# A change to a kernel

A Trainium2 kernel in raw Bass. Each change is traced through the code before it is run; then its result is given, and at the end why.

## The inputs

From the reference program:

~~~python
kernel_name = 'mk_decoder_postln_d1_seqx_r8_016e7c'
~~~

The reference program's inputs, by name, type and shape:

~~~text
x: float32 [16, 128, 256]
ctx_2048: float32 [16, 128, 256]
L0_attn_Wq: float32 [2048, 256]
L0_attn_Wk: float32 [2048, 256]
L0_attn_Wv: float32 [2048, 256]
L0_attn_Wa: float32 [2048, 256]
L0_attn_ba: float32 [2048]
L0_attn_Wb: float32 [16, 256]
L0_attn_bb: float32 [16]
L0_attn_Wg: float32 [2048, 256]
L0_attn_Wo: float32 [256, 2048]
L0_attn_qc_w: float32 [2048, 1, 4]
L0_attn_qc_b: float32 [2048]
L0_attn_kc_w: float32 [2048, 1, 4]
L0_attn_kc_b: float32 [2048]
L0_attn_vc_w: float32 [2048, 1, 4]
L0_attn_vc_b: float32 [2048]
L0_attn_ln_g: float32 [128]
L0_attn_ln_b: float32 [128]
L0_xattn_ssm_kernel: float32 [16, 256]
L0_xattn_D: float32 [16]
L0_ffn_gate_weight: float32 [64, 256]
L0_ffn_Wg: float32 [64, 176, 256]
L0_ffn_Wu: float32 [64, 176, 256]
L0_ffn_Wd: float32 [64, 256, 176]
L0_ffn_Sg: float32 [352, 256]
L0_ffn_Su: float32 [352, 256]
L0_ffn_Sd: float32 [256, 352]
~~~

## The kernel

This version passes the check below. Parts that the changes do not touch are left out, as marked.

~~~python
from contextlib import ExitStack
import concourse.bass as bass
import numpy as np
from concourse import mybir
FP32 = mybir.dt.float32
BF16 = mybir.dt.bfloat16
INT32 = mybir.dt.int32
UINT32 = mybir.dt.uint32
ALU = mybir.AluOpType
ACT = mybir.ActivationFunctionType
AXIS_X = mybir.AxisListType.X
P = 128
B, T, D = 16, 128, 256
# ... lines 14 to 23 left out
E, M, TOPK, GROUPS, TOPG, CAP = 64, 176, 6, 8, 3, 96
MS = 352
# ... lines 26 to 31 left out
    def sb(self, name, shape, dt=FP32):
        return self.ctx.enter_context(self.nc.sbuf_tensor(name, shape, dt))
# ... lines 34 to 45 left out
def projections(nc, xT, w_heads, waT, ba, wbT, bb_col, bb_row, a_dram, bv_dram, gram_dram, beta_dram):
# ... lines 47 to 50 left out
    K_SCALE, Q_SCALE = 1.0 / DH, float(DH) ** -0.5
    SET = 4
    SETS = H // SET
    with ExitStack() as ctx:
# ... lines 55 to 66 left out
        ones = m.sb("p1_ones", [1, P])
# ... lines 68 to 84 left out
        made = m.sem("p1_made")
# ... lines 86 to 110 left out
        def _(sp):
# ... lines 112 to 115 left out
            sp.dma_start(ba_sb[:], ba.broadcast_to([3, H * P])).then_inc(consts, DMA)
# ... lines 117 to 145 left out
        def _(pool):
            nc.gpsimd.memset(ones[:], 1.0).then_inc(made, 1)
            nc.gpsimd.memset(ones3[:], 1.0).then_inc(made, 1)
            nc.gpsimd.memset(ident[:], 0.0).then_inc(made, 1)
            pool.wait_ge(made, 3)
            nc.gpsimd.affine_select(out=ident[:], in_=ident[:], compare_op=ALU.not_equal, fill=1.0, base=0,
                                    pattern=[[-1, P]], channel_multiplier=1).then_inc(made, 1)
# ... lines 153 to 173 left out
        def _(pe):
            pe.wait_ge(consts, DMA * 5)
            pe.wait_ge(made, 4)
# ... lines 177 to 180 left out
            for b in range(B):
# ... lines 182 to 184 left out
                last = nc.tensor.matmul(ps_gram[:, 0, b * H:(b + 1) * H], ones[:], bbr_sb[:], start=False, stop=True)
# ... lines 186 to 291 left out
        def _(dve):
            dve.wait_ge(consts, DMA * 5)
            dve.wait_ge(made, 4)
            at = 0
            def then(ins):
                nonlocal at
                at += 1
                ins.then_inc(split, 1)
                dve.wait_ge(split, at)
            for part in range(3):
                if part < 2:
                    then(nc.vector.tensor_copy(ba_low[:], ba_sb[:]))
                    then(nc.vector.tensor_copy(ba_part[:], ba_low[:]))
# ... lines 305 to 308 left out
                if part == 0:
                    then(nc.vector.tensor_scalar(ba_sel[:], piece[:], mine, None, ALU.mult))
                else:
                    then(nc.vector.scalar_tensor_tensor(out=ba_sel[:], in0=piece[:], scalar=mine, in1=ba_sel[:],
                                                        op0=ALU.mult, op1=ALU.add))
                if part < 2:
                    then(nc.vector.tensor_tensor(out=ba_sb[:], in0=ba_sb[:], in1=ba_part[:], op=ALU.subtract))
            then(nc.vector.tensor_copy(ba_parts[:], ba_sel[:]))
            assert at == SPLIT, at
            dve.wait_ge(beta_sig, 2)
            def conv(hs, j, u):
# ... lines 320 to 324 left out
                for s in range(1, TAPS):
                    if s > 1:
                        dve.wait_ge(tap, at * 2 + s - 1)
                    nc.vector.scalar_tensor_tensor(
                        out=yv[:, :, s:], in0=pv[:, :, 0:T - s],
                        scalar=par[j % 2][:, kind, TAPS - 1 - s:TAPS - s],
                        in1=yv[:, :, s:], op0=ALU.mult, op1=ALU.add).then_inc(
# ... lines 332 to 356 left out
def recurrence(nc, a_dram, bv_dram, gram_dram, beta_dram, hist_dram, sums_dram, o_dram):
# ... lines 358 to 364 left out
    HALF = C // 2
# ... lines 366 to 372 left out
    PAIRS = HALF * (HALF + 1) // 2
# ... lines 374 to 381 left out
    with ExitStack() as ctx:
# ... lines 383 to 443 left out
        STEPS = sum(HALF_STEPS) + MIDDLE + 1
# ... lines 445 to 466 left out
        def _(dve):
            for g in range(GR):
                nc.vector.memset(zo[g][:], 0.0).then_inc(zo_zero, 1)
            def leaf(c, g):
                at = c * GR + g
                base = at * STEPS
                count = [0]
                def done(ins):
                    count[0] += 1
                    ins.then_inc(step_done, 1)
                    return count[0]
                def after(n):
                    if n:
                        dve.wait_ge(step_done, base + n)
                def mul(out, in0, in1):
                    return done(nc.vector.tensor_tensor(out=out, in0=in0, in1=in1, op=ALU.mult))
                def add(out, in0, in1):
                    return done(nc.vector.tensor_tensor(out=out, in0=in0, in1=in1, op=ALU.add))
                def add_scaled(acc, row, scalar):
                    return done(nc.vector.scalar_tensor_tensor(out=acc, in0=row, scalar=scalar, in1=acc,
                                                               op0=ALU.mult, op1=ALU.add))
# ... lines 488 to 495 left out
                def step(half, k, p_at, w_at, u_at):
# ... lines 497 to 500 left out
                    if k:
                        old, side = state(g, s - 1), zo[g][:, 0, s - 1, :]
                        after(p_at)
# ... lines 504 to 513 left out
                    if k:
                        after(max(w_at, u_at))
                        w_at = mul(new[:, 0:k, :], old[:, 0:k, :], dec[half][:, k:k + 1, :].broadcast_to([P, k, DH]))
                    side_at = 0
                    for r in range(k):
                        if k >= CHAINS and r % 2:
                            after(side_at)
# ... lines 521 to 524 left out
                        else:
                            after(z_at)
                            z_at = add_scaled(z, old[:, r, :], gram(half, r, s))
                    if k >= CHAINS:
                        after(max(z_at, side_at))
                        z_at = add(z, z, side)
                    after(max(z_at, w_at))
# ... lines 532 to 534 left out
                    assert base + u_at == rows_at(at, s), (u_at, rows_at(at, s) - base)
                    return p_at, w_at, u_at
                p_at = w_at = u_at = o_at = 0
                for k in range(HALF):
                    p_at, w_at, u_at = step(0, k, p_at, w_at, u_at)
                    if k % 4 == 3:
                        after(p_at)
                        if k == HALF - 1:
                            after(u_at)
# ... lines 544 to 546 left out
                        assert base + o_at == scaled_at(at, k // 4)
                after(o_at)
                for f in range(2):
                    h_at = mul(zo[g][:, f, HALF:, :], zo[g][:, f, HALF:, :], pp[:, HALF - 1:HALF, :].broadcast_to([P, HALF, DH]))
                w_at = done(nc.vector.tensor_copy(w[g][:, 0, :], pp[:, HALF - 1, :]))
                dve.wait_ge(hi_in, c * (GR * DMA) + (g + 1) * DMA)
                after(w_at)
                p_at = done(nc.vector.tensor_copy(pp[:, 0, :], dec[1][:, 0, :]))
                for k in range(1, HALF):
                    after(p_at)
                    p_at = mul(pp[:, k, :], pp[:, k - 1, :], dec[1][:, k, :])
                after(max(p_at, w_at))
                d_at = mul(zo[g][:, 0, 0, :], pp[:, HALF - 1, :], w[g][:, 0, :])
                if 0 < c < ROUNDS:
                    after(d_at)
                    dve.wait_ge(kept[g], c * 2)
                    for r0, rows in pieces(c):
                        nc.vector.tensor_tensor(out=hist[g][:, r0:r0 + rows], in0=hist[g][:, r0:r0 + rows],
                                                in1=zo[g][:, 0, 0:1, :].broadcast_to([P, rows, DH]),
                                                op=ALU.mult).then_inc(hist_done[g], 1)
                after(h_at)
                for q in range(2):
                    dve.wait_ge(x_done, at * BANKS + q + 1)
                    rows = slice(HALF + q * 4, HALF + q * 4 + 4)
                    z_at = add(zo[g][:, 0, rows, :], zo[g][:, 0, rows, :], ps_x[:, q])
                after(z_at)
# ... lines 573 to 575 left out
                for k in range(HALF):
                    p_at, w_at, u_at = step(1, k, p_at, w_at, u_at)
                    if k == 3:
                        dve.wait_ge(x_done, at * BANKS + BANKS)
                        for q in range(2):
                            rows = slice(HALF + q * 4, HALF + q * 4 + 4)
                            o_at = add(zo[g][:, 1, rows, :], zo[g][:, 1, rows, :], ps_x[:, q])
                        after(o_at)
                        dve.sem_inc(x_read, 1)
                        o_at = mul(zo[g][:, 1, HALF:, :], zo[g][:, 1, HALF:, :], pp[:])
                        assert base + o_at == scaled_at(at, 2)
                after(max(d_at, u_at))
                mul(zo[g][:, 0, 1:1 + HALF, :], w[g][:, 1:1 + HALF, :], pp[:, HALF - 1:HALF, :].broadcast_to([P, HALF, DH]))
                assert count[0] == STEPS, (count[0], STEPS)
                after(count[0])
# ... lines 591 to 597 left out
        def _(pool):
# ... lines 599 to 648 left out
            nc.gpsimd.affine_select(out=ident[:], in_=ident[:], compare_op=ALU.not_equal, fill=1.0, base=0,
                                    pattern=[[-1, P]], channel_multiplier=1).then_inc(cleared, 1)
            nc.gpsimd.affine_select(out=own_head[:], in_=own_head[:], compare_op=ALU.is_ge, fill=0.0, base=0,
                                    pattern=[[-HALF, H]], channel_multiplier=1).then_inc(cleared, 1)
            pool.wait_ge(cleared, 4)
            nc.gpsimd.affine_select(out=own_head[:], in_=own_head[:], compare_op=ALU.is_ge, fill=0.0, base=HALF - 1,
                                    pattern=[[HALF, H]], channel_multiplier=-1).then_inc(cleared, 1)
# ... lines 656 to 791 left out
        def _(act):
            act.wait_ge(cleared, CLEARED)
            def diagonals(n):
                for p in range(n * DO, (n + 1) * DO):
                    at, rest = divmod(p, 2 * PAIRS)
                    c, g = divmod(at, GR)
                    half, q = divmod(rest, PAIRS)
# ... lines 799 to 841 left out
            made = 0
            near_blocks(0)
            for at in range(LEAVES):
                units = UNITS if 0 < at <= ROUNDS * GR else 0
                b = 0
                def past(s, made):
                    half, k = divmod(s, HALF)
                    until = min((at * 2 + half) * (PAIRS // DO) + (k + 1) * (k + 2) // 2 // DO + NDO, LEAVES * 2 * PAIRS // DO)
                    for n in range(made, until):
# ... lines 851 to 853 left out
                    return max(made, until)
                if 0 < at <= (ROUNDS - 1) * GR:
                    keep(at - 1)
                for s in range(HALF):
                    made = past(s, made)
# ... lines 859 to 866 left out
                for s in range(HALF, C):
                    made = past(s, made)
# ... lines 869 to 872 left out
class Steps:
    def __init__(self, eng, sem, base):
        self.eng, self.sem, self.base, self.n = eng, sem, base, 0
    def done(self, ins):
        ins.then_inc(self.sem, 1)
        self.n += 1
        return self.n
    def after(self, n):
        self.eng.wait_ge(self.sem, self.base + n)
def moments(nc, st, stats, mean, var, tmp, width):
    me, ce, mo, co = (stats[:, :, i] for i in (1, 2, 4, 5))
    diff = st.done(nc.vector.tensor_tensor(out=tmp, in0=me, in1=mo, op=ALU.subtract))
    total = st.done(nc.vector.tensor_tensor(out=mean, in0=me, in1=mo, op=ALU.add))
    m2 = st.done(nc.vector.tensor_tensor(out=var, in0=ce, in1=co, op=ALU.add))
    st.after(diff)
    square = st.done(nc.vector.scalar_tensor_tensor(out=tmp, in0=tmp, scalar=0.25, in1=tmp, op0=ALU.mult, op1=ALU.mult))
    st.after(total)
    half = st.done(nc.vector.tensor_scalar(mean, mean, 0.5, None, ALU.mult))
    st.after(m2)
    scaled = st.done(nc.vector.tensor_scalar(var, var, 1.0 / width, EPS, ALU.mult, ALU.add))
    st.after(max(square, half, scaled))
    st.after(st.done(nc.vector.tensor_tensor(out=var, in0=var, in1=tmp, op=ALU.add)))
MOMENT_STEPS = 7
def attention_out(nc, x, xT, o_dram, wgT, woT, ln_g, ln_b, x1_dram, x1T_dram):
    PB = 2
    PAIRS = B // PB
    HEADS4 = H // 4
    with ExitStack() as ctx:
# ... lines 901 to 916 left out
        res = [m.sb(f"p3_res{b}", [T, D]) for b in range(PB)]
# ... lines 918 to 927 left out
        made = m.sem("p3_made")
# ... lines 929 to 944 left out
        STEPS = NORM_STEPS + PB * 2 + MOMENT_STEPS
# ... lines 946 to 968 left out
        def _(pool):
            nc.gpsimd.memset(ident[:], 0.0).then_inc(made, 1)
            nc.gpsimd.memset(neg_half[:], -0.5).then_inc(made, 1)
            pool.wait_ge(made, 2)
            nc.gpsimd.affine_select(out=ident[:], in_=ident[:], compare_op=ALU.not_equal, fill=1.0, base=0,
                                    pattern=[[-1, P]], channel_multiplier=1).then_inc(made, 1)
# ... lines 975 to 999 left out
        def _(pe):
            pe.wait_ge(gate_in, 2 * DMA)
            pe.wait_ge(made, 3)
# ... lines 1003 to 1092 left out
        def _(dve):
            def normalize(p, st):
                for b in range(PB):
# ... lines 1096 to 1098 left out
                    st.after(last)
                    moments(nc, st, stats[b][:], hm[b][:], hr[b][:], ht[b][:], DH)
                    dve.sem_inc(head_var, 1)
                for b in range(PB):
# ... lines 1103 to 1110 left out
                    st.after(last)
                    ins.then_inc(normed, 1)
            def residual(p, st):
                for b in range(PB):
                    dve.wait_ge(x_in[b], p * DMA + DMA)
                    dve.wait_ge(out_mm, p * PB + b + 1)
                    last = st.done(nc.vector.tensor_tensor(out=res[b][:], in0=ps_o[b][:, 0:D], in1=xr[b][:], op=ALU.add))
                for b in range(PB):
                    st.after(last - PB + 1 + b)
                    done = st.done(nc.vector.bn_stats(out=rstats[:, b, :], in_=res[b][:]))
                st.after(done)
# ... lines 1122 to 1124 left out
                for b in range(PB):
# ... lines 1126 to 1129 left out
                    nc.vector.tensor_scalar(x1[b][:], res[b][:], rm[:, b:b + 1], rr[:, b:b + 1], ALU.subtract,
# ... lines 1131 to 1147 left out
        self.rows = m.sb("p4_rows", [P, B, D])
# ... lines 1149 to 1155 left out
def long_conv(nc, carry, ctxR, kpad, dcol, x1_dram, x1T_dram, kz_dram, gwT, sguT, sdT, buf_dram, sums_dram):
    HPAIR = HK // 2
    PAIRC = HD2 * HD2
    with ExitStack() as ctx:
# ... lines 1160 to 1172 left out
        made = m.sem("p4_made")
# ... lines 1174 to 1178 left out
        rows_in, blank, late_in = m.sem("p4_rows_in"), m.sem("p4_blank"), m.sem("p4_late_in")
# ... lines 1180 to 1199 left out
        def _(pool):
            nc.gpsimd.memset(ident[:], 0.0).then_inc(made, 1)
            nc.gpsimd.memset(neg_half[:], -0.5).then_inc(made, 1)
            nc.gpsimd.iota(empty_i[:], pattern=[[0, 1]], base=TOK, channel_multiplier=1).then_inc(made, 1)
            pool.wait_ge(made, 3)
            nc.gpsimd.affine_select(out=ident[:], in_=ident[:], compare_op=ALU.not_equal, fill=1.0, base=0,
                                    pattern=[[-1, P]], channel_multiplier=1).then_inc(made, 1)
            pool.wait_ge(ctx_in, DMA)
            with pool.Fori(0, HPAIR) as hp:
                for j in range(2):
                    pool.wait_ge(head_free, hp * 2 + j + 1)
                    c0 = (hp * 2 + j) * HD2
                    for k in range(KT):
                        ck = c_sb[:, k, :, bass.ds(c0, HD2)]
                        nc.gpsimd.tensor_tensor(
                            out=prod[j][:, k].rearrange("p b (i j) -> p b i j", i=HD2),
                            in0=ck.unsqueeze(3).broadcast_to([P, B, HD2, HD2]),
                            in1=ck.unsqueeze(2).broadcast_to([P, B, HD2, HD2]), op=ALU.mult).then_inc(prod_done, 1)
# ... lines 1218 to 1239 left out
        def _(dve):
            dve.wait_ge(k_in, 2 * DMA)
            nc.vector.tensor_tensor(out=kz[:, P - 1:P], in0=kz[:, P - 1:P], in1=dk[:], op=ALU.add).then_inc(kz_add, 1)
            dve.sem_inc(bank_free, 4)
            nc.vector.memset(zeros[:], 0.0).then_inc(blank, 1)
            nc.vector.memset(empty[:], 0.0).then_inc(blank, 1)
            dve.wait_ge(blank, 2)
            dve.wait_ge(made, 3)
            nc.vector.tensor_copy(empty[:, D + E:D + E + 1].bitcast(INT32), empty_i[:]).then_inc(blank, 1)
            dve.wait_ge(x1t_in, DMA)
            with dve.Fori(0, HPAIR) as hp:
                for j in range(2):
                    for c in range(KT):
# ... lines 1253 to 1256 left out
                        nc.vector.tensor_tensor(
                            out=wy[c][:].rearrange("p b (j i) -> p b j i", j=HD2),
                            in0=ps_y[n][:].rearrange("p a (b j i) -> p (a b) j i", j=HD2, i=HD2),
                            in1=stream.unsqueeze(2).broadcast_to([P, B, HD2, HD2]), op=ALU.mult).then_inc(bank_free, 1)
                        dve.wait_ge(bank_free, hp * 4 + n + 5)
                        nc.vector.tensor_reduce(out=xa[:, c, :, bass.ds((hp * 2 + j) * HD2, HD2)],
                                                in_=wy[c][:].rearrange("p b (j i) -> p b j i", j=HD2),
                                                axis=AXIS_X, op=ALU.add).then_inc(summed, 1)
        @block.scalar
        def _(act):
            act.wait_ge(x1t_in, DMA)
            act.wait_ge(blank, 3)
            act.dma_start(buf_dram.rearrange("(e p) n -> p e n", p=CAP),
                          empty[:].unsqueeze(1).broadcast_to([CAP, E, ROW])).then_inc(zeroed, DMA)
            for j in range(SUMS):
                act.dma_start(sums_dram[j][TOK:TOK + CAP, :], zeros[0:CAP, :]).then_inc(zeroed, DMA)
                if j:
                    act.dma_start(sums_dram[j][0:TOK, :].rearrange("(i p) n -> p i n", p=P),
                                  zeros[:].unsqueeze(1).broadcast_to([P, TOK // P, D])).then_inc(zeroed, DMA)
# ... lines 1276 to 1281 left out
def experts(nc, carry, spent, spent_later, wguT, wdT, buf_dram, sums_dram, out):
    free = iter(spent + spent_later)
    NT = TOK // P
    MH = M // 2
    SM = MS // MH
    MAIN, TAIL = M - P // 2, P // 2
    WROW = KT * 2 * M + D
    NPRE, NW, XPRE, NX, NY = 10, 16, 8, 12, 6
    KEPT = 16384.0
    with ExitStack() as outer:
        m = Pool(nc, outer)
        over_t = m.sb("p5_over_t", [E, TOK])
        last_e = m.sb("p5_last_e", [E, D])
        w = [m.sb(f"p5_w{i}", [P, WROW]) for i in range(NPRE)]
        wt = [m.sb(f"p5_wt{i}", [TAIL, D]) for i in range(NPRE)]
        xe = [m.sb(f"p5_xe{i}", [CAP, ROW]) for i in range(XPRE)]
        w_in = [m.sem(f"p5_w_in{i}", next(free)) for i in range(NPRE)]
        xe_in = [m.sem(f"p5_xe_in{i}", next(free)) for i in range(XPRE)]
        ident, neg_half = carry.ident, carry.neg_half
        with ExitStack() as ctx:
            m = Pool(nc, ctx)
            xa, res, shared, gw, sgu, sd = carry.streams, carry.rows, carry.streams, carry.gw, carry.sgu, carry.sd
            xT = m.sb("p5_xT", [P, KT, TOK])
            acc = m.sb("p5_acc", [P, NT, ROW])
            rows, score, token = acc[:, :, 0:D], acc[:, :, D:D + E], acc[:, :, D + E:D + E + 1]
# ... lines 1307 to 1323 stand in the diff
            sg = [m.sb(f"p5_sg{i}", [MH, 512]) for i in range(2)]
            gx = [m.sb(f"p5_gx{i}", [MH, 512]) for i in range(2)]
            ux = [m.sb(f"p5_ux{i}", [MH, 512]) for i in range(2)]
            hs = [m.sb(f"p5_hs{i}", [MH, SM, 512]) for i in range(2)]
            rstats = [m.sb(f"p5_xstats{i}", [P, 4, 6]) for i in range(2)]
            rm, rr, rt, shift = ([m.sb(f"p5_x{n}{i}", [P, 4]) for i in range(2)] for n in ("mean", "rstd", "tmp", "shift"))
            ps_r = m.ps("p5_ps_r", [P, NT, E])
            ps_gu = [m.ps(f"p5_ps_gu{i}", [P, 512]) for i in range(4)]
            ps_g, ps_u = [ps_gu[i][0:MH, :] for i in range(2)], [ps_gu[i + 2][0:MH, :] for i in range(2)]
            ps_d = [m.ps(f"p5_ps_d{i}", [P, 512]) for i in range(2)]
            ps_c = ps_d[1][:, 0:E]
            made = m.sem("p5_made")
            xa_turned, res_ready, normed, x2_turned, x2t_cp = (
                m.sem(f"p5_{n}") for n in ("xa_turned", "res_ready", "normed", "x2_turned", "x2t_cp"))
            row_var, row_rstd, row_shift = (m.sem(f"p5_x2_{n}") for n in ("var", "rstd", "shift"))
            logits, steps = m.sem("p5_logits"), m.sem("p5_steps")
            shifted, exped = m.sem("p5_shifted"), m.sem("p5_exped")
            selected, chosen, ranked, cnt_read = (m.sem(f"p5_{n}") for n in ("selected", "chosen", "ranked", "cnt_read"))
            slots_ready = m.sem("p5_slots_ready")
            QT = NT // 4
            MADE = 9
            up_mm, sig_done, gx_done, ux_done = (m.sem(f"p5_{n}") for n in ("up_mm", "sig_done", "gx_done", "ux_done"))
            silu_done, h_done, down_mm, down_cp = (m.sem(f"p5_{n}") for n in ("silu_done", "h_done", "down_mm", "down_cp"))
            silu_late, h_late = m.sem("p5_silu_late"), m.sem("p5_h_late")
# ... lines 1348 to 1354 stand in the diff
                sp.sem_clear(range(spent_later[0], spent_later[-1] + 1))
                for e in range(NPRE):
                    sp.dma_start(w[e][:], wguT[e]).then_inc(w_in[e], DMA)
                    sp.dma_start(wt[e][:], wdT[e]).then_inc(w_in[e], DMA)
                sp.wait_ge(base_made, 1)
                sp.dma_start(sums_dram[0][0:TOK, :].rearrange("(i p) n -> p i n", p=P), shared).then_inc(base_out, DMA)
                sp.wait_ge(sent, DMA * NT * TOPK)
                for e in range(XPRE):
                    sp.dma_start(xe[e][:], buf_dram[e * CAP:(e + 1) * CAP, :]).then_inc(xe_in[e], DMA)
                sp.wait_ge(base_out, DMA)
# ... lines 1365 to 1385 stand in the diff
                    pool.wait_ge(gx_done, n + 1)
                    nc.gpsimd.tensor_tensor(out=gx[i][:], in0=gx[i][:], in1=sg[i][:], op=ALU.mult).then_inc(silu_done, 1)
                    pool.wait_ge(silu_done, n + 1)
                    pool.wait_ge(ux_done, n + 1)
                    if q >= 2:
                        pool.wait_ge(down_mm, (q - 1) * 4)
                    nc.gpsimd.tensor_tensor(out=hs[q % 2][:, s, :], in0=gx[i][:], in1=ux[i][:], op=ALU.mult).then_inc(h_done, 1)
                for i in range(NT):
                    pool.wait_ge(slots_ready, i // QT + 1)
                    for k in range(TOPK):
                        nc.gpsimd.indirect_dma_start(
                            out=buf_dram, out_offset=bass.IndirectOffsetOnAxis(ap=target_i[:, k, i:i + 1], axis=0),
                            in_=acc[:, i, :], in_offset=None, bounds_check=SLOTS - 1, oob_is_err=False).then_inc(sent, DMA)
                pool.wait_ge(sent, DMA * NT * TOPK)
            @block.tensor
            def _(pe):
                def turn_streams(p):
                    if p >= 4:
                        pe.wait_ge(res_ready, p - 3)
                    for r in range(2):
                        for k in range(KT):
                            last = nc.tensor.transpose(ps_gu[p % 4][:, r * D + k * P:r * D + (k + 1) * P], xa[:, k, 2 * p + r, :], ident[:])
# ... lines 1408 to 1414 left out
                            last = nc.tensor.transpose(ps_d[p % 2][:, (2 * k + r) * P:(2 * k + r + 1) * P],
                                                       acc[:, 2 * p + r, k * P:(k + 1) * P], ident[:])
                    last.then_inc(x2_turned, 1)
                def gate_logits(p):
                    pe.wait_ge(x2t_cp, p + 1)
                    for i in (2 * p, 2 * p + 1):
                        for k in range(KT):
                            last = nc.tensor.matmul(ps_r[:, i, :], xT[:, k, i * P:(i + 1) * P], gw[:, k, :],
                                                    start=(k == 0), stop=(k == KT - 1))
                    last.then_inc(logits, 1)
                def up(q):
                    for s in range(SM):
                        n, i = q * SM + s, s % 2
                        if n >= 2:
                            pe.wait_ge(gx_done, n - 1)
                            pe.wait_ge(ux_done, n - 1)
                        for half, ps in ((0, ps_g), (1, ps_u)):
                            for k in range(KT):
                                last = nc.tensor.matmul(ps[i], sgu[:, k, half, s * MH:(s + 1) * MH],
                                                        xT[:, k, q * 512:(q + 1) * 512], start=(k == 0), stop=(k == KT - 1))
                        last.then_inc(up_mm, 1)
                def down(q):
# ... lines 1437 to 1443 stand in the diff
                        for s in range(SM):
                            last = nc.tensor.matmul(ps_d[t % 2][:, 0:D], hs[q % 2][:, s, t * P:(t + 1) * P], sd[:, s, :],
                                                    start=(s == 0), stop=(s == SM - 1))
                        last.then_inc(down_mm, 1)
                for p in range(4):
                    turn_streams(p)
                for p in range(8):
                    if p + 4 < 8:
                        turn_streams(p + 4)
                    turn_rows(p)
                    if p:
                        gate_logits(p - 1)
                gate_logits(7)
# ... lines 1457 to 1465 stand in the diff
                for half in halves:
# ... lines 1467 to 1477 stand in the diff
                pe.wait_ge(gx_done, 4 * SM)
                pe.wait_ge(ux_done, 4 * SM)
                for i in range(NT):
                    last = nc.tensor.transpose(ps_gu[i // 4][0:E, i % 4 * P:(i % 4 + 1) * P], over[:, i, :], ident[:])
                    if i % 4 == 3:
                        last.then_inc(down_mm, 1)
            @block.scalar
            def _(act):
                def normalise(g):
                    act.wait_ge(row_shift, g + 1)
                    for i in range(4):
                        nc.scalar.activation(acc[:, 4 * g + i, 0:D], res[:, 4 * g + i, :], ACT.Identity,
                                             bias=shift[g % 2][:, i:i + 1], scale=rr[g % 2][:, i:i + 1]).then_inc(normed, 1)
                def keep_turned(p):
                    act.wait_ge(x2_turned, p + 1)
                    nc.scalar.copy(xT[:, :, 2 * p * P:(2 * p + 2) * P],
                                   ps_d[p % 2][:].rearrange("p (k t) -> p k t", k=KT)).then_inc(x2t_cp, 1)
                def keep_up(q):
                    for s in range(SM):
                        n, i = q * SM + s, s % 2
                        act.wait_ge(up_mm, n + 1)
                        if n >= 2:
                            act.wait_ge(h_done, min(n - 1, LATE * SM))
                        if n - 1 > LATE * SM:
                            act.wait_ge(h_late, n - 1 - LATE * SM)
                        nc.scalar.activation(sg[i][:], ps_g[i], ACT.Sigmoid).then_inc(sig_done, 1)
                        nc.scalar.copy(gx[i][:], ps_g[i]).then_inc(gx_done, 1)
                        nc.scalar.copy(ux[i][:], ps_u[i]).then_inc(ux_done, 1)
                def keep_down(q):
                    for t in range(4):
                        act.wait_ge(down_mm, q * 4 + t + 1)
                        nc.scalar.copy(shared[:, q * 4 + t, :], ps_d[t % 2][:, 0:D]).then_inc(down_cp, 1)
# ... lines 1510 to 1514 left out
                nc.scalar.activation(exps, a1, ACT.Exp).then_inc(exped, 1)
# ... lines 1516 to 1523 left out
                for j in range(4):
                    act.wait_ge(down_mm, 4 * 4 + j + 1)
                    nc.scalar.copy(over_t[:, j * 512:(j + 1) * 512], ps_gu[j][0:E, :]).then_inc(down_cp, 1)
                act.wait_ge(down_cp, 4 * 4 + 4)
            @block.vector
            def _(dve):
                st = Steps(dve, steps, 0)
                tt, ts, stt = nc.vector.tensor_tensor, nc.vector.tensor_scalar, nc.vector.scalar_tensor_tensor
                def then(ins):
                    st.after(st.done(ins))
                def by_tile(ap):
                    return ap.unsqueeze(2).broadcast_to([P, NT, E])
                def shift_of(g):
                    dve.wait_ge(row_rstd, g + 1)
                    stt(out=shift[g % 2][:], in0=rm[g % 2][:], scalar=-1.0, in1=rr[g % 2][:],
                        op0=ALU.mult, op1=ALU.mult).then_inc(row_shift, 1)
                for g in range(4):
                    for p in (2 * g, 2 * g + 1):
                        dve.wait_ge(xa_turned, p + 1)
                        pair = res[:, 2 * p:2 * p + 2, :]
                        tt(out=pair, in0=ps_gu[p % 4][:].rearrange("p (r n) -> p r n", n=D), in1=pair, op=ALU.add).then_inc(res_ready, 1)
                    if g:
                        shift_of(g - 1)
                    dve.wait_ge(res_ready, 2 * g + 2)
                    for i in range(4):
                        done = st.done(nc.vector.bn_stats(out=rstats[g % 2][:, i, :], in_=res[:, 4 * g + i, :]))
                    st.after(done)
                    if g >= 2:
                        dve.wait_ge(normed, (g - 1) * 4)
                    moments(nc, st, rstats[g % 2][:], rm[g % 2][:], rr[g % 2][:], rt[g % 2][:], D)
                    dve.sem_inc(row_var, 1)
                shift_of(3)
# ... lines 1556 to 1562 stand in the diff
                dve.wait_ge(exped, 1)
# ... lines 1564 to 1602 stand in the diff
                nc.vector.tensor_copy(cnt[:], ps_c).then_inc(cnt_read, 1)
                dve.wait_ge(cnt_read, 1)
                def slots(quarter):
                    tiles = slice(quarter * QT, (quarter + 1) * QT)
                    by_expert = [P, QT, E]
                    pos, ok, end, v, o = ps_r[:, tiles, :], a1[:, tiles, :], a2[:, tiles, :], val[:, tiles, :], over[:, tiles, :]
                    st.done(ts(ok, pos, float(CAP - 1), None, ALU.is_le))
                    st.done(tt(out=end, in0=pos, in1=cnt[:].unsqueeze(1).broadcast_to(by_expert), op=ALU.is_equal))
                    then(stt(out=v, in0=pos, scalar=float(CAP), in1=slot0[:].unsqueeze(1).broadcast_to(by_expert),
                             op0=ALU.min, op1=ALU.add))
                    then(tt(out=ok, in0=ok, in1=end, op=ALU.max))
                    then(stt(out=o, in0=ok, scalar=0.0, in1=sel[:, tiles, :], op0=ALU.is_equal, op1=ALU.mult))
                    then(stt(out=v, in0=o, scalar=KEPT, in1=v, op0=ALU.mult, op1=ALU.add))
                    then(tt(out=v, in0=v, in1=sel[:, tiles, :], op=ALU.mult))
                    for k in range(TOPK):
                        hit = (a1, a2)[k % 2][:, tiles, :]
                        then(stt(out=hit, in0=rank[:, tiles, :], scalar=float(k + 1), in1=v, op0=ALU.is_equal, op1=ALU.mult))
                        last = st.done(nc.vector.tensor_reduce(out=vk[:, k, tiles], in_=hit, axis=AXIS_X, op=ALU.add))
                    st.after(last)
# ... lines 1622 to 1636 stand in the diff
                dve.wait_ge(down_cp, 4 * 4)
                tt(out=shared, in0=shared, in1=rows, op=ALU.add).then_inc(base_made, 1)
        with ExitStack() as ctx:
            m = Pool(nc, ctx)
            w = w + [m.sb(f"p5_w{i}", [P, WROW]) for i in range(NPRE, NW)]
            wt = wt + [m.sb(f"p5_wt{i}", [TAIL, D]) for i in range(NPRE, NW)]
            xe = xe + [m.sb(f"p5_xe{i}", [CAP, ROW]) for i in range(XPRE, NX)]
            xt = [m.sb(f"p5_xt{i}", [P, KT, CAP]) for i in range(4)]
            sg = [m.sb(f"p5_esg{i}", [P, 2 * CAP]) for i in range(3)]
            hh = [m.sb(f"p5_eh{i}", [MAIN, CAP]) for i in range(3)]
            ht = [m.sb(f"p5_eht{i}", [TAIL, CAP]) for i in range(3)]
            yw = [m.sb(f"p5_yw{i}", [CAP, D]) for i in range(NY)]
            lasts = m.sb("p5_lasts", [CAP, 8, D])
            ps_x = [m.ps(f"p5_ps_x{i}", [P, 2 * D]) for i in range(2)]
            ps_e = [m.ps(f"p5_ps_e{i}", [P, 2 * D]) for i in range(4)]
            ps_y = [m.ps(f"p5_ps_y{i}", [P, 2 * D]) for i in range(2)]
            w_in = w_in + [m.sem(f"p5_w_in{i}") for i in range(NPRE, NW)]
            xe_in = xe_in + [m.sem(f"p5_xe_in{i}") for i in range(XPRE, NX)]
            x_turned, xt_cp, up_mm, sig_done, gated, h_done = (
                m.sem(f"p5_e_{n}") for n in ("x_turned", "xt_cp", "up_mm", "sig_done", "gated", "h_done"))
            down_mm = m.sem("p5_e_down_mm")
            y_added = [m.sem(f"p5_y_added{i}", next(free)) for i in range(NY)]
# ... lines 1659 to 1665 left out
            def _(sp):
# ... lines 1667 to 1671 left out
                for e in range(E):
                    new = e + NW
                    if new < E:
                        sp.wait_ge(down_mm, e + 1)
# ... lines 1676 to 1689 left out
            def _(pool):
                for e in range(E):
# ... lines 1692 to 1694 left out
                    nc.gpsimd.indirect_dma_start(
                        out=sums_dram[e % SUMS],
                        out_offset=bass.IndirectOffsetOnAxis(ap=xe[e % NX][:, D + E:D + E + 1].bitcast(INT32), axis=0),
                        in_=yw[e % NY][:], in_offset=None, compute_op=ALU.add).then_inc(y_added[e % NY], DMA)
# ... lines 1699 to 1701 left out
            def _(pe):
# ... lines 1703 to 1710 left out
                def up(e):
                    wk = [w[e % NW][:, k * 2 * M:(k + 1) * 2 * M] for k in range(KT)]
                    arrived(pe, w_in, NW, e, 2 * DMA)
                    pe.wait_ge(xt_cp, e + 1)
                    if e >= 4:
                        pe.wait_ge(h_done, e - 3)
                    ps = ps_e[e % 4]
                    for k in range(KT):
                        nc.tensor.matmul(ps[:, 0:CAP], wk[k][:, 0:P], xt[e % 4][:, k, :], start=(k == 0), stop=(k == KT - 1))
                    for k in range(KT):
                        nc.tensor.matmul(ps[:, CAP:2 * CAP], wk[k][:, MAIN:M + TAIL], xt[e % 4][:, k, :], start=(k == 0), stop=(k == KT - 1))
                    for k in range(KT):
                        last = nc.tensor.matmul(ps[0:MAIN, UP], wk[k][:, M + TAIL:2 * M], xt[e % 4][:, k, :],
                                                start=(k == 0), stop=(k == KT - 1))
                    last.then_inc(up_mm, 1)
                def down(e):
                    pe.wait_ge(h_done, e + 1)
                    if e >= 2:
                        pe.wait_ge(last_cp, e - 1)
                    y = ps_y[e % 2][0:CAP, 0:D]
                    nc.tensor.matmul(y, hh[e % 3][:], w[e % NW][0:MAIN, KT * 2 * M:WROW], start=True, stop=False)
                    nc.tensor.matmul(y, ht[e % 3][:], wt[e % NW][:], start=False, stop=True).then_inc(down_mm, 1)
                for e in range(3):
                    turn(e)
                for e in range(2):
                    up(e)
                for e in range(E):
                    if e + 3 < E:
                        turn(e + 3)
                    if e + 2 < E:
                        up(e + 2)
                    down(e)
            @block.scalar
            def _(act):
# ... lines 1745 to 1749 left out
                def keep(e):
                    act.wait_ge(down_mm, e + 1)
# ... lines 1752 to 1766 left out
            def _(dve):
# ... lines 1768 to 1773 left out
                def gate(e):
# ... lines 1775 to 1778 left out
                    if e >= 3:
                        dve.wait_ge(down_mm, e - 2)
# ... lines 1781 to 1792 left out
        with ExitStack() as ctx:
# ... lines 1794 to 1825 left out
            def _(pool):
# ... lines 1827 to 1830 left out
                for n in range(NT // NG):
                    pool.wait_ge(rest_in[n], 2 * DMA)
                    nc.gpsimd.tensor_tensor(out=tiles_of(1, n), in0=tiles_of(1, n), in1=tiles_of(2, n),
                                            op=ALU.add).then_inc(rest_sum, 1)
# ... lines 1835 to 1853 left out
            def _(dve):
# ... lines 1855 to 1860 left out
                for n in range(NT // NG):
                    dve.wait_ge(first_in[n], DMA)
                    dve.wait_ge(over_mm, (n + 1) * NG)
                    for i in range(0, NG, 2):
                        pair = slice(n * NG + i, n * NG + i + 2)
                        done = st.done(nc.vector.tensor_tensor(out=part[0][:, pair, :], in0=part[0][:, pair, :],
                                                               in1=ps_o[:, pair, :], op=ALU.add))
# ... lines 1868 to 1870 left out
                    st.after(done)
                    st.after(st.done(nc.vector.tensor_tensor(out=tiles_of(0, n), in0=tiles_of(0, n), in1=tiles_of(1, n), op=ALU.add)))
                    for i in range(NG):
                        done = st.done(nc.vector.bn_stats(out=rstats[n % 2][:, i, :], in_=part[0][:, n * NG + i, :]))
                    st.after(done)
# ... lines 1876 to 1900 left out
def host_layout(i):
# ... lines 1902 to 1912 left out
    up = np.concatenate([f["Wu"][:, M - P // 2:M, :], f["Wu"][:, 0:M - P // 2, :]], 1)
    wgu = np.concatenate([f["Wg"], up], 1).reshape(E, 2 * M, KT, P).transpose(0, 3, 2, 1).reshape(E, P, -1)
# ... lines 1915 to 1938 left out
~~~

## The check

Each version is built for the chip and then run in the instruction-level simulator with its race detector on. The run must end, and the outputs must be finite and agree with the reference within bounds. A version can fail by a data race, a semaphore race, a deadlock, NaN or inf, wrong values, a read of memory that it has not written, or a refusal by the build. The simulator fills memory that was never written with NaN and refuses most reads of bytes that still belong to an earlier tile. The race detector takes semaphore waits and drains, with what follows from them, as order. Queue order serves between TensorE's matmuls and transposes, except in the row-tile case below; on another engine it does not order a compute instruction's write after an earlier compute instruction's read, whatever the distance. It also counts as data races, when nothing orders them, two engines on one PSUM bank and 32-partition quadrant, reads included; two matmuls from different row tiles of one tiling mode into one bank and quadrant; and two Pool instructions in which different Q7 cores both read or both write the same 16 partitions, the cores being counted from each operand's start partition. A wait on an engine's compute instruction covers its earlier compute instructions. Most reads of SBUF or PSUM bytes last written under another tensor's name are refused, padding included.

## Change 1, to the kernel above

~~~diff
--- before.py
+++ after.py
@@ -1307,17 +1307,22 @@
             shared = shared[:].rearrange("p k b t -> p (k b t)").rearrange("p (i n) -> p i n", n=D)
             target_i = m.sb("p5_target_i", [P, TOPK, NT], INT32)
             token_i = m.sb("p5_token_i", [P, NT], INT32)
-            ones, tri = m.sb("p5_ones", [P, P]), m.sb("p5_tri", [P, P])
+            ones, blank, tri = (m.sb(f"p5_{n}", [P, P]) for n in ("ones", "blank", "tri"))
             reset = m.sb("p5_reset", [P, NT, E])
-            reset_g = m.sb("p5_reset_g", [P, NT, GROUPS])
             slot0_i = m.sb("p5_slot0_i", [P, E], INT32)
             slot0 = m.sb("p5_slot0", [P, E])
-            exps, a1, a2, a3 = (res[:, 4 * j:4 * j + 4, :].rearrange("p a n -> p (a n)").rearrange("p (t e) -> p t e", e=E)
-                                for j in range(4))
+            SENT, TAKEN, GS = -2.0, -1.0, 2 * GROUPS - TOPG
+            exps = res[:, 0:4, :].rearrange("p a n -> p (a n)").rearrange("p (t e) -> p t e", e=E)
+            cand, rest = (res[:, j:j + 5, :].rearrange("p a n -> p (a n)")[:, 0:NT * (E + 2)].rearrange("p (t e) -> p t e", e=E + 2)
+                          for j in (4, 9))
+            a1, a2 = cand[:, :, 0:E], rest[:, :, 0:E]
             over, sel, rank, val = (m.sb(f"p5_{n}", [P, NT, E]) for n in ("over", "sel", "rank", "val"))
-            pre = m.sb("p5_pre", [P, NT + 1, E])
+            pre = m.sb("p5_pre", [P, E, NT])
+            sel_t = val[:].rearrange("p t e -> p (t e)")
+            reset_t = over[:].rearrange("p t e -> p (t e)").rearrange("p (e t) -> p e t", t=NT)
             top8 = m.sb("p5_top8", [P, NT, 8])
-            gs, g_in, g_eq, g_rank = (m.sb(f"p5_{n}", [P, NT, GROUPS]) for n in ("gs", "g_in", "g_eq", "g_rank"))
+            gs, g_rest = (m.sb(f"p5_{n}", [P, NT, GS]) for n in ("gs", "g_rest"))
+            g_in = m.sb("p5_g_in", [P, NT, GROUPS])
             t1, t2 = m.sb("p5_t1", [P, NT]), m.sb("p5_t2", [P, NT])
             cnt = m.sb("p5_cnt", [P, E])
             vk = m.sb("p5_vk", [P, TOPK, NT])
@@ -1348,7 +1353,7 @@
             sent = m.sem("p5_sent")
             over_made, base_made, base_out = m.sem("p5_over_made"), m.sem("p5_base_made"), m.sem("p5_base_out")
             block = ctx.enter_context(nc.Block())
-            LATE = 3
+            LATE = 2
             @block.sync
             def _(sp):
                 sp.sem_clear(range(spent[0], spent[-1] + 1))
@@ -1365,21 +1370,21 @@
             @block.gpsimd
             def _(pool):
                 nc.gpsimd.memset(ones[:], 1.0).then_inc(made, 1)
+                nc.gpsimd.memset(blank[:], 0.0).then_inc(made, 1)
                 nc.gpsimd.memset(reset[:], 1.0).then_inc(made, 1)
-                nc.gpsimd.memset(reset_g[:], 1.0).then_inc(made, 1)
+                nc.gpsimd.memset(reset_t, 1.0).then_inc(made, 1)
                 nc.gpsimd.iota(slot0_i[:], pattern=[[CAP, E]], base=-1, channel_multiplier=0).then_inc(made, 1)
                 nc.gpsimd.iota(token_i[:], pattern=[[P, NT]], base=0, channel_multiplier=1).then_inc(made, 1)
-                pool.wait_ge(made, 5)
-                nc.gpsimd.affine_select(out=tri[:], in_=ones[:], compare_op=ALU.is_ge, fill=0.0, base=0,
+                pool.wait_ge(made, 6)
+                nc.gpsimd.affine_select(out=tri[:], in_=blank[:], compare_op=ALU.is_ge, fill=-1.0, base=0,
                                         pattern=[[1, P]], channel_multiplier=-1).then_inc(made, 1)
-                nc.gpsimd.affine_select(out=reset_g[:], in_=reset_g[:], compare_op=ALU.not_equal, fill=0.0, base=0,
-                                        pattern=[[0, NT], [1, GROUPS]], channel_multiplier=0).then_inc(made, 1)
                 for g in range(4):
                     pool.wait_ge(row_var, g + 1)
                     nc.gpsimd.tensor_tensor(out=rr[g % 2][:], in0=rr[g % 2][:], in1=neg_half[:], op=ALU.pow).then_inc(row_rstd, 1)
                 nc.gpsimd.affine_select(out=reset[:], in_=reset[:], compare_op=ALU.not_equal, fill=0.0, base=0,
                                         pattern=[[0, NT], [1, E]], channel_multiplier=0).then_inc(made, 1)
-                nc.gpsimd.memset(pre[:, 0, :], 0.0).then_inc(made, 1)
+                nc.gpsimd.affine_select(out=reset_t, in_=reset_t, compare_op=ALU.not_equal, fill=0.0, base=0,
+                                        pattern=[[0, E], [1, NT]], channel_multiplier=0).then_inc(made, 1)
                 for n in range(LATE * SM):
                     q, s, i = n // SM, n % SM, n % 2
                     pool.wait_ge(sig_done, n + 1)
@@ -1437,7 +1442,7 @@
                     if q < LATE:
                         pe.wait_ge(h_done, (q + 1) * SM)
                     else:
-                        pe.wait_ge(h_late, SM)
+                        pe.wait_ge(h_late, (q - LATE + 1) * SM)
                     for t in range(4):
                         if q * 4 + t >= 2:
                             pe.wait_ge(down_cp, q * 4 + t - 1)
@@ -1457,9 +1462,6 @@
                 pe.wait_ge(res_ready, 8)
                 up(0)
                 up(1)
-                down(0)
-                up(2)
-                down(1)
                 pe.wait_ge(made, MADE)
                 halves = [slice(h * NT // 2, (h + 1) * NT // 2) for h in range(2)]
                 pe.wait_ge(selected, 1)
@@ -1467,11 +1469,13 @@
                     nc.tensor.matmul(ps_r[:, half, :], tri[:], sel[:, half, :], start=True, stop=False)
                 pe.wait_ge(chosen, 1)
                 for half in halves:
-                    nc.tensor.matmul(ps_r[:, half, :], ones[:], pre[:, half, :], start=False, stop=True)
-                pe.wait_ge(down_cp, 8)
-                nc.tensor.matmul(ps_c, ones[:], pre[:, NT, :], start=True, stop=True).then_inc(ranked, 1)
+                    nc.tensor.matmul(ps_r[:, half, :], ones[:], pre[:, :, half].rearrange("p e t -> p t e"), start=False, stop=True)
+                nc.tensor.matmul(ps_c, ones[:], pre[:, :, NT - 1], start=True, stop=True).then_inc(ranked, 1)
+                pe.wait_ge(cnt_read, 1)
+                down(0)
+                up(2)
+                down(1)
                 up(3)
-                pe.wait_ge(cnt_read, 1)
                 down(2)
                 down(3)
                 pe.wait_ge(over_made, 1)
@@ -1556,7 +1560,9 @@
                 then(nc.vector.memset(acc[:, :, D + E:], 0.0))
                 dve.wait_ge(made, MADE)
                 st.done(nc.vector.tensor_copy(token.bitcast(INT32), token_i[:].unsqueeze(2)))
-                then(nc.vector.tensor_copy(slot0[:], slot0_i[:]))
+                st.done(nc.vector.tensor_copy(slot0[:], slot0_i[:]))
+                st.done(nc.vector.memset(gs[:, :, GROUPS:], SENT))
+                then(nc.vector.memset(cand[:, :, E:], SENT))
                 dve.wait_ge(logits, 8)
                 then(nc.vector.tensor_reduce(out=t1[:], in_=ps_r[:], axis=AXIS_X, op=ALU.max))
                 tt(out=a1, in0=ps_r[:], in1=by_tile(t1[:]), op=ALU.subtract).then_inc(shifted, 1)
@@ -1564,39 +1570,31 @@
                 then(nc.vector.tensor_reduce(out=t1[:], in_=exps, axis=AXIS_X, op=ALU.add))
                 then(nc.vector.reciprocal(t2[:], t1[:]))
                 then(tt(out=score, in0=exps, in1=by_tile(t2[:]), op=ALU.mult))
-                then(nc.vector.tensor_reduce(out=gs[:],
+                then(nc.vector.tensor_reduce(out=gs[:, :, 0:GROUPS],
                                              in_=score.rearrange("p t (g e) -> p t g e", g=GROUPS), axis=AXIS_X, op=ALU.max))
                 for i in range(NT):
-                    last = st.done(nc.vector.max(top8[:, i, :], gs[:, i, :]))
+                    last = st.done(nc.vector.max(top8[:, i, :], gs[:, i, 0:GROUPS]))
                 st.after(last)
-                third = top8[:, :, TOPG - 1].unsqueeze(2).broadcast_to([P, NT, GROUPS])
-                st.done(tt(out=g_in[:], in0=gs[:], in1=third, op=ALU.is_gt))
-                then(tt(out=g_eq[:], in0=gs[:], in1=third, op=ALU.is_equal))
-                then(nc.vector.tensor_reduce(out=t1[:], in_=g_in[:], axis=AXIS_X, op=ALU.add))
-                flat_g = [a[:].rearrange("p t g -> p (t g)") for a in (reset_g, g_eq, g_rank)]
-                st.done(nc.vector.tensor_tensor_scan(flat_g[2], flat_g[0], flat_g[1], 0.0, ALU.mult, ALU.add))
-                then(ts(t2[:], t1[:], -1.0, float(TOPG), ALU.mult, ALU.add))
-                then(tt(out=g_rank[:], in0=g_rank[:], in1=t2[:].unsqueeze(2).broadcast_to([P, NT, GROUPS]), op=ALU.is_le))
-                then(tt(out=g_eq[:], in0=g_eq[:], in1=g_rank[:], op=ALU.mult))
-                then(tt(out=g_in[:], in0=g_in[:], in1=g_eq[:], op=ALU.add))
+                then(nc.vector.memset(top8[:, :, TOPG:], SENT))
+                for i in range(NT):
+                    last = st.done(nc.vector.match_replace(g_rest[:, i, :], top8[:, i, :], gs[:, i, :], TAKEN))
+                st.after(last)
+                then(ts(g_in[:], g_rest[:, :, 0:GROUPS], TAKEN, None, ALU.is_equal))
                 then(tt(out=a1.rearrange("p t (g e) -> p t g e", g=GROUPS), in0=score.rearrange("p t (g e) -> p t g e", g=GROUPS),
                         in1=g_in[:].unsqueeze(3).broadcast_to([P, NT, GROUPS, E // GROUPS]), op=ALU.mult))
                 for i in range(NT):
                     last = st.done(nc.vector.max(top8[:, i, :], a1[:, i, :]))
                 st.after(last)
-                kth = by_tile(top8[:, :, TOPK - 1])
-                st.done(tt(out=a2, in0=a1, in1=kth, op=ALU.is_gt))
-                then(tt(out=a3, in0=a1, in1=kth, op=ALU.is_equal))
-                then(nc.vector.tensor_reduce(out=t1[:], in_=a2, axis=AXIS_X, op=ALU.add))
+                then(nc.vector.memset(top8[:, :, TOPK:], SENT))
+                for i in range(NT):
+                    last = st.done(nc.vector.match_replace(rest[:, i, :], top8[:, i, :], cand[:, i, :], TAKEN))
+                st.after(last)
+                then(ts(sel[:], a2, TAKEN, None, ALU.is_equal))
                 flat_reset, flat_rank, flat_sel = (a[:].rearrange("p t e -> p (t e)") for a in (reset, rank, sel))
-                then(nc.vector.tensor_tensor_scan(flat_rank, flat_reset, a3.rearrange("p t e -> p (t e)"), 0.0, ALU.mult, ALU.add))
-                then(ts(t2[:], t1[:], -1.0, float(TOPK), ALU.mult, ALU.add))
-                then(tt(out=rank[:], in0=rank[:], in1=by_tile(t2[:]), op=ALU.is_le))
-                then(tt(out=a3, in0=a3, in1=rank[:], op=ALU.mult))
-                then(tt(out=sel[:], in0=a3, in1=a2, op=ALU.add))
                 dve.sem_inc(selected, 1)
-                for i in range(NT):
-                    then(tt(out=pre[:, i + 1, :], in0=pre[:, i, :], in1=sel[:, i, :], op=ALU.add))
+                then(nc.vector.tensor_copy(sel_t.rearrange("p (e t) -> p t e", t=NT), sel[:]))
+                then(nc.vector.tensor_tensor_scan(pre[:].rearrange("p e t -> p (e t)"), over[:].rearrange("p t e -> p (t e)"),
+                                                  sel_t, 0.0, ALU.mult, ALU.add))
                 dve.sem_inc(chosen, 1)
                 then(nc.vector.tensor_tensor_scan(flat_rank, flat_reset, flat_sel, 0.0, ALU.mult, ALU.add))
                 dve.wait_ge(ranked, 1)
@@ -1622,15 +1620,16 @@
                     nc.vector.tensor_copy(target_i[:, :, tiles], vk[:, :, tiles]).then_inc(slots_ready, 1)
                 slots(0)
                 slots(1)
-                for s in range(SM):
-                    n, i = LATE * SM + s, s % 2
+                for late in range(2 * SM):
+                    n, i = LATE * SM + late, late % 2
+                    q, s = n // SM, n % SM
                     dve.wait_ge(sig_done, n + 1)
                     dve.wait_ge(gx_done, n + 1)
                     tt(out=gx[i][:], in0=gx[i][:], in1=sg[i][:], op=ALU.mult).then_inc(silu_late, 1)
-                    dve.wait_ge(silu_late, s + 1)
+                    dve.wait_ge(silu_late, late + 1)
                     dve.wait_ge(ux_done, n + 1)
-                    dve.wait_ge(down_mm, (LATE - 1) * 4)
-                    tt(out=hs[LATE % 2][:, s, :], in0=gx[i][:], in1=ux[i][:], op=ALU.mult).then_inc(h_late, 1)
+                    dve.wait_ge(down_mm, (q - 1) * 4)
+                    tt(out=hs[q % 2][:, s, :], in0=gx[i][:], in1=ux[i][:], op=ALU.mult).then_inc(h_late, 1)
                 slots(2)
                 slots(3)
                 tt(out=over[:], in0=over[:], in1=score, op=ALU.mult).then_inc(over_made, 1)
~~~

### Trace

1. Inventory, in diff order.
- Buffers: adds `blank` and drops `reset_g`. `cand` and `rest` become 66-wide views of `res` rows 4..8 and 9..13, with `a1`/`a2` inside them. `pre` becomes `[P, E, NT]`, `sel_t` aliases `val`, `reset_t` aliases `over`, and `gs`/`g_rest` are 13 wide.
- `LATE` goes from 3 to 2.
- Pool: new memsets, `tri` built from `blank` with fill -1, and `reset_t` zeroed at t = 0. All of these count on `made`.
- PE: `h_late` threshold in `down`; `down(0)`, `up(2)`, `down(1)` move behind `cnt_read`; the rank matmuls read a strided `pre`; the `down_cp` 8 wait is removed.
- DVE: sentinel memsets before the `logits` wait, `match_replace` selection, a transposed copy and scan for `pre`, and a late SwiGLU loop over two quarters.

2. Space. `blank` adds 512 B per partition and `reset_g` frees 512. `pre` shrinks from 4352 to 4096. `gs`, `g_rest` and `g_in` take 832 + 832 + 512 = 2176 against four times 512 = 2048. The net is -128 B, so there is no pressure.

3. `made` count. Four memsets and two iotas give 6, which matches `pool.wait_ge(made, 6)`. `tri` makes 7, `reset` 8 and `reset_t` 9. `MADE = 9` is therefore met exactly, and both in-place selects come after their memsets through the wait on 6.

4. Rank arithmetic. `tri[p, j]` keeps 0 where j - p >= 0 and is -1 elsewhere, so the first matmul gives minus the number of selected tokens with p > j. `pre` is now inclusive over tiles, and its column sum counts everything through the current tile. The sum is the inclusive rank, as before. `pre[:, :, NT - 1]` is the total, which `ps_c` needs. The scan runs over (e t), with zeros in `reset_t` at t = 0, so each expert restarts. The values agree.

5. PSUM. Each half of `ps_r` is 8 * 64 = 512 fp32, one bank, with one start=True matmul followed by one start=False. `ps_c` lies in `ps_d[1]`. Does it still need the removed wait on `down_cp` 8? Before this point `ps_d[1]` was last read by `keep_turned(7)`, and `gate_logits(7)` waits `x2t_cp` 8. `down(0)` writes that bank only after `pe.wait_ge(cnt_read, 1)`. This is ordered.

6. Does the new PE order deadlock with LATE = 2? SM = 352 / 88 = 4.
- Pool handles n = 0..7, where `q >= 2` never holds, so it does not need `down_mm`.
- ACT at n = 9 waits `h_done` 8. At n = 10 it waits `h_late` 1, which DVE gives for n = 8 after `down_mm` 4 from `down(0)`. At n = 14 it waits `h_late` 5, from DVE's n = 12, which needs `down_mm` 8 from `down(1)`. PE issues that before `up(3)`.
- `down(2)` waits `h_late` 4 and `down(3)` waits 8, the final count.
- ACT's order of `keep_up`/`keep_down` is in lines left out. The printed waits form no cycle by themselves.
- `hs[0]` for q = 2 is rewritten after `down_mm` 4 and `hs[1]` for q = 3 after 8, so reuse is guarded.

7. Selection. Group top8 keeps 3 values and sets 5 to -2. `gs` has 13 - 8 = 5 sentinel columns to absorb those five. The expert stage keeps 6, and two sentinels match columns 64 and 65 of `cand`. Scores are nonnegative, so -1 marks only taken entries. Every step is followed by a `steps` wait.

8. Where do the sentinels of `cand` land, and who still reads those bytes? `cand` is `res[:, 4:9, :]` flattened, its first 16 * 66 = 1056 elements. `then(nc.vector.memset(cand[:, :, E:], SENT))` writes offsets 66t + 64 and 66t + 65. For t = 0 that is 64 and 65, in row 4. For t = 7 it is 526 and 527, in row 6. For t = 15 it is 1054 and 1055. Rows 4..7 cover 0..1023, so the last pair is row 8, columns 30 and 31.

9. Row 8 is read by ACT in `normalise(2)`: `nc.scalar.activation(acc[:, 4 * g + i, 0:D], res[:, 4 * g + i, :], ...)` with g = 2, i = 0. That is the ninth increment of `normed`.
 - DVE's highest wait on `normed` is `dve.wait_ge(normed, (g - 1) * 4)` at g = 3, so 8. That covers rows 0..7 only.
 - `normalise(2)` is released by `row_shift` 3, which DVE itself raises in `shift_of(2)` during g = 3.

10. Could another wait between `shift_of(2)` and the memset order it?
 - `res_ready` 8 and `steps` are DVE's own.
 - `row_rstd` 4 and `made` 9 come from Pool, whose printed path up to them waits only on `made` and `row_var` (a DVE increment).
 - `xa_turned` 8 was met before `shift_of(2)` released that read, so it cannot follow the read.
 - `dve.wait_ge(logits, 8)` would close it through `turn_rows` and ACT's results, but it stands after the memset.
 The printed run from `shift_of(3)` into the diff is continuous, so no unseen wait intervenes. The Trainium skill's overview says engines run in parallel and synchronise only through semaphores, and that unsynchronised access to one memory is a hazard. ACT's read of row 8 and DVE's write of columns 30..31 are therefore unordered.

11. Remaining early writes. The memset of `gs[:, :, GROUPS:]` has its own tile. `acc[:, :, D + E:]` does not overlap ACT's columns 0:D. The `a1` and `rest` writes come after `logits` 8, and for them all of `res` is free.

12. Forecast. The rank algebra, the `made` count and the late-quarter pipeline close. The sentinel memset of `cand` spills two elements per partition into `res` row 8 while ACT's third normalise group may still be reading it. No semaphore covers this on any schedule, so the race detector should report an SBUF data race before any output is compared. If the write really ran first, two columns of tile 8 would also be wrong, but the race comes first.

Verdict before the run: it fails with a data race (chance of passing: 4 in 100).

### Result

The version failed with a data race.

~~~text
RaceCondition: Single-core race (core 0)
WRITE(p4_rows) without proper synchronization with prior op READ(p4_rows) which is Activation instruction #2563, but this WRITE is only synchronized with Activation instructions through #2560.
Prior Instruction I-21489 : ACT Activation wait:S[p5_x2_shift]>=3 out=[dt.float32@p5_acc_set+2592:[[5184, 128], [1, 256]]] in=[dt.float32@p4_rows_set+2048:[[4096, 128], [1, 256]], dt.float32@p5_xshift0_set:[[4, 128], [1, 1]], dt.float32@p5_xrstd0_set:[[4, 128], [1, 1]], 0] func=ActivationFunctionType.Identity  update:S[p5_normed]++1
Current Instruction I-21743 : DVE Memset out=[dt.float32@p4_rows_set+1088:[[4096, 128], [66, 16], [1, 2]]] mode=Const constant=3221225472  update:S[p5_steps]++1
~~~

## Trying a fix

Steps 8 to 10 found this fault. The read is instruction #2563 of `normalise(2)` on row 8, `p4_rows_set+2048`; the memset starts at `+1088`, row 4 column 64. DVE has synchronised only through #2560. The `cand` sentinel write must follow `dve.wait_ge(logits, 8)`.

~~~diff
--- before.py
+++ after.py
@@ -1562,7 +1562,7 @@
                 st.done(nc.vector.tensor_copy(token.bitcast(INT32), token_i[:].unsqueeze(2)))
                 st.done(nc.vector.tensor_copy(slot0[:], slot0_i[:]))
-                st.done(nc.vector.memset(gs[:, :, GROUPS:], SENT))
-                then(nc.vector.memset(cand[:, :, E:], SENT))
+                then(nc.vector.memset(gs[:, :, GROUPS:], SENT))
                 dve.wait_ge(logits, 8)
+                st.done(nc.vector.memset(cand[:, :, E:], SENT))
                 then(nc.vector.tensor_reduce(out=t1[:], in_=ps_r[:], axis=AXIS_X, op=ALU.max))
                 tt(out=a1, in0=ps_r[:], in1=by_tile(t1[:]), op=ALU.subtract).then_inc(shifted, 1)
~~~

`logits` 8 follows `x2t_cp` 8, and the rows turned for it come from ACT's normalised output, so the `res` reads are finished before the sentinels land. The next `then` waits for the moved memset too, and the number of `steps` increments is unchanged. `gs` gets its own wait. The remaining risk is a fault hidden behind the race, in `match_replace`, the strided rank matmul or ACT's unprinted order of late quarters; the printed waits and counts close, so passing is likely. Chance of passing: 86 in 100.

The patched version passed the check.

The pass confirms that the moved memset is ordered after the read of row 8, and that no second fault shows in the simulator; the patched version was not run on a chip. That `logits` 8 follows the reads of `res` rests on the waits of `turn_rows`, which stand in lines left out; the pass bears it out. The patch cures the fault and keeps the whole change. It gives up only the chance to write the sentinels of `cand` before the logits arrive. By the code, a later place before the second `match_replace` loop would serve as well.

## Why change 1 failed

The deciding rule comes from the message and from the Trainium skill's overview: engines synchronise only through semaphores, so a write into bytes that another engine reads needs a wait that covers that read.

Before the change, the scratch views over `res` rows 4 and up were first written after `dve.wait_ge(logits, 8)`, with `a1`.

A chip could be harmed too, with ACT normalising -2 in two columns of tile 8 (not run).

The trace in hindsight. Steps 8 to 10 decided it and hold. Step 8 ran the stride to its last trip, step 9 named the reading instruction and the wait that falls short, and step 10 tried the other waits and noted that `logits` stands too late.

Step 6 rested partly on ACT lines that are left out. The pass of the patched version, which keeps the rank algebra, the `made` count, the PE order and the late loop, settles those doubts for the simulator.

To carry over. When a scratch view over a live buffer gains padding columns, compute the last element of its strided write, see which extra row it enters, and check that the write is ordered, directly or through other waits, after every earlier access of those bytes by another engine.
